# A change to a kernel

A Trainium2 kernel in Tile for eight cores. Each change is traced through the code before it is run; then its result is given, and at the end why.

## The inputs

From the reference program:

~~~python
kernel_name = 'mk_recurrent_d1_jaxref_r4_cca3bb'
~~~

The reference program's inputs, by name, type and shape, before any split over the cores:

~~~text
L0_attn_x: bfloat16 [4, 512, 512]
L0_attn_W_Q: bfloat16 [16, 512, 128]
L0_attn_W_K: bfloat16 [16, 512, 128]
L0_attn_W_V: bfloat16 [16, 512, 128]
L0_attn_W_O: bfloat16 [16, 128, 512]
L0_attn_b_Q: bfloat16 [16, 128]
L0_attn_b_K: bfloat16 [16, 128]
L0_attn_b_V: bfloat16 [16, 128]
L0_attn_b_O: bfloat16 [512]
L0_ffn_gate_w: bfloat16 [1408, 512]
L0_ffn_up_w: bfloat16 [1408, 512]
L0_ffn_down_w: bfloat16 [512, 1408]
L0_ffn_gate_s: bfloat16 [1408]
L0_ffn_up_s: bfloat16 [1408]
L0_ffn_down_s: bfloat16 [512]
~~~

## The kernel

This version passes the check below.

~~~python
import math
import concourse.bass as bass
import concourse.libnrt as libnrt
from concourse import mybir
from concourse.masks import make_identity
from concourse.replica_groups import get_dma_mask_from_physical
AF = mybir.ActivationFunctionType
ALU = mybir.AluOpType
AX = mybir.AxisListType
ET = mybir.EngineType
BF = mybir.dt.bfloat16
F32 = mybir.dt.float32
ALL = ("core_a", "core_b", "hbm")
NH = 8
NI = 176
NC_I = 11
SC = 1.0 / math.sqrt(128.0)
LO, HI = 1e-25, 1e20
def input_shard_spec():
    return {
        "L0_attn_x": (("core_a", "core_b"), None, None),
        "L0_attn_W_Q": ("hbm", None, None),
        "L0_attn_W_K": ("hbm", None, None),
        "L0_attn_W_V": ("hbm", None, None),
        "L0_attn_W_O": ("hbm", None, None),
        "L0_attn_b_Q": ("hbm", None),
        "L0_attn_b_K": ("hbm", None),
        "L0_attn_b_V": ("hbm", None),
        "L0_ffn_gate_w": (ALL, None),
        "L0_ffn_up_w": (ALL, None),
        "L0_ffn_down_w": (ALL, None),
        "L0_ffn_gate_s": (ALL,),
        "L0_ffn_up_s": (ALL,),
        "L0_ffn_down_s": (ALL,),
    }
def _target(arm, r):
    node = arm.pa.node_id
    lg = arm.logical - arm.logical % 8 + r
    pa = libnrt.PhysicalAddress.from_phys(libnrt.logical_to_physical_core_id(lg, node), node)
    return pa, get_dma_mask_from_physical(arm.pa.phys, pa.phys)
def _nbits(m):
    return bin(m).count("1")
def kernel(tc, ins, outs):
    nc = tc.nc
    I = {k[3:]: v for k, v in ins.items()}
    out = outs[0]
    x = I["attn_x"]
    with tc.sbuf_pool(name="const", bufs=1) as cp, tc.sbuf_pool(name="work", bufs=3) as wp, \
            tc.psum_pool(name="ps", bufs=2) as pp:
        x_sb = cp.tile([128, 4, 512], BF, name="x_sb")
        xm = cp.tile([128, 2, 512], BF, name="xm")
        vec = cp.tile([16, 128], BF, name="vec")
        gw = cp.tile([88, 2, 512], BF, name="gw")
        uw = cp.tile([88, 2, 512], BF, name="uw")
        raw = cp.tile([128, 2, 4, 176], BF, name="raw")
        gub = cp.tile([128, 2, 176], BF, name="gub")
        dw = cp.tile([64, 1408], BF, name="dw")
        fsc = cp.tile([64, 1], BF, name="fsc")
        fsf = cp.tile([64, 1], F32, name="fsf")
        WQ = cp.tile([128, NH, 512], BF, name="WQ")
        WK = cp.tile([128, NH, 512], BF, name="WK")
        WV = cp.tile([128, NH, 512], BF, name="WV")
        WO = cp.tile([128, NH, 512], BF, name="WO")
        bO = cp.tile([128, 512], BF, name="bO")
        mine = cp.tile([128, 2112], BF, name="mine")
        every = cp.tile([128, 8, 2112], BF, name="every")
        xn = cp.tile([128, 4, 512], BF, name="xn")
        xnT = cp.tile([128, 4, 512], BF, name="xnT")
        xnTm = cp.tile([128, 4, 256], BF, name="xnTm")
        bVb = cp.tile([128, NH, 128], BF, name="bVb")
        acc = cp.tile([128, 4, 512], F32, name="acc")
        sp = cp.tile([128, 4, 512], BF, name="sp")
        srecv = cp.tile([128, 2, 512], BF, name="srecv")
        stot = cp.tile([128, 2, 512], BF, name="stot")
        yg = cp.tile([128, 2, 512], BF, name="yg")
        gr = cp.tile([128, 8, 2, 512], BF, name="gr")
        for t, eng in ((0, nc.sync), (3, nc.scalar), (1, nc.sync), (2, nc.sync)):
            eng.dma_start(out=x_sb[:, t, :], in_=x[0, 128 * t:128 * t + 128, :])
        for w, wname in ((gw, "ffn_gate_w"), (uw, "ffn_up_w")):
            nc.sync.dma_start(out=w[:], in_=I[wname].rearrange("(a p) d -> p a d", a=2))
        def wload(dst, name, lo, hi):
            nc.sync.dma_start(out=dst[:, lo:hi, :],
                              in_=I[name][lo:hi].rearrange("h (p c) e -> p h (c e)", p=128))
        for lo, hi in ((0, 1), (1, 2), (2, 4), (4, 6), (6, 7), (7, 8)):
            wload(WQ, "attn_W_Q", lo, hi)
            wload(WK, "attn_W_K", lo, hi)
            wload(WV, "attn_W_V", lo, hi)
            if lo == 0:
                for k, bname in enumerate(("attn_b_Q", "attn_b_K")):
                    nc.sync.dma_start(out=vec[8 * k:8 * k + 8, :], in_=I[bname][:, :])
                nc.sync.dma_start(out=bVb[:], in_=I["attn_b_V"].rearrange("(o h) e -> o h e", o=1).broadcast_to([128, NH, 128]))
                for k, sname in enumerate(("ffn_gate_s", "ffn_up_s")):
                    nc.sync.dma_start(out=gub[:, k, :],
                                      in_=I[sname].rearrange("(o i) -> o i", o=1).broadcast_to([128, 176]))
            if lo == 1:
                nc.sync.dma_start(out=dw[:], in_=I["ffn_down_w"][:, :])
            nc.sync.dma_start(out=WO[:, lo:hi, :], in_=I["attn_W_O"][lo:hi].rearrange("h e d -> e h d"))
        nc.sync.dma_start(out=bO[:], in_=I["attn_b_O"].rearrange("(o d) -> o d", o=1).broadcast_to([128, 512]))
        warm = cp.tile([128, 128], BF, name="warm")
        nc.vector.memset(warm[:], 0.0)
        tiny = cp.tile([128, 1], F32, name="tiny")
        nc.vector.memset(tiny[:], 1.0)
        mhalf = cp.tile([128, 1], F32, name="mhalf")
        nc.vector.memset(mhalf[:], -0.5)
        ident = cp.tile([128, 128], BF, name="ident")
        mv = cp.tile([128, 4, 2], F32, name="mv")
        rstd = cp.tile([128, 4], F32, name="rstd")
        ve = cp.tile([128, 4], F32, name="ve")
        nmean = cp.tile([128, 1], F32, name="nmean")
        bcol = cp.tile([128, 16], F32, name="bcol")
        stt = [cp.tile([128, 6], F32, name=f"st{t}") for t in range(3)]
        scr = cp.tile([128, 512], BF, name="scr")
        etiny = cp.tile([128, 2], F32, name="etiny")
        def warmup(n):
            pwm = pp.tile([128, 128], F32, name="z", bufs=1)
            for _ in range(n):
                nc.tensor.matmul(pwm[:], warm[:], warm[:], start=True, stop=True)
        def bn(t):
            nc.vector.bn_stats(stt[t][:], x_sb[:, t, :])
        def aggr(t):
            nc.vector.bn_aggr(mv[:, t, :], stt[t][:])
        def rsq(t):
            eng = nc.gpsimd if t in (1, 3) else nc.vector
            eng.tensor_scalar(out=ve[:, t:t + 1], in0=mv[:, t, 1:2], scalar1=1e-5, scalar2=None, op0=ALU.add)
            nc.gpsimd.tensor_tensor(out=rstd[:, t:t + 1], in0=ve[:, t:t + 1], in1=mhalf[:], op=ALU.pow)
        def apply(t):
            nc.vector.tensor_scalar(out=xn[:, t, :], in0=x_sb[:, t, :], scalar1=mv[:, t, 0:1],
                                    scalar2=rstd[:, t:t + 1], op0=ALU.subtract, op1=ALU.mult)
        def act_mean(t):
            nc.scalar.activation(scr[:], x_sb[:, t, :], AF.Copy, scale=1.0 / 512, accum_out=mv[:, t, 0:1])
            nc.scalar.mul(nmean[:], mv[:, t, 0:1], -1.0 / math.sqrt(512.0))
        def act_var(t):
            nc.scalar.activation(scr[:], x_sb[:, t, :], AF.Square, bias=nmean[:], scale=1.0 / math.sqrt(512.0),
                                 accum_out=mv[:, t, 1:2])
        pxs = {}
        def xtr(t):
            px = pxs[t] = (pp.tile([128, 4, 128], BF, name="pt") if t in (0, 3) else
                           pp.tile([128, 4, 128], BF, name="z", bufs=1))
            xv = xn[:, t, :].rearrange("p (d c) -> p d c", c=4)
            for c in range(4):
                nc.tensor.transpose(px[:, c, :], xv[:, :, c], ident[:])
        def xev(t, eng):
            (nc.vector.tensor_copy if eng == "v" else nc.scalar.copy)(out=xnT[:, :, 128 * t:128 * t + 128], in_=pxs[t][:])
        p0 = {}
        def proj0(t):
            lo, hi = 128 * t, 128 * t + 128
            for nm, W in (("q", WQ), ("k", WK), ("v", WV)):
                if nm not in p0:
                    p0[nm] = pp.tile([128, 512], F32, name="s", bufs=3)
                for c in range(4):
                    w, xx = W[:, 0, 128 * c:128 * c + 128], xnT[:, c, lo:hi]
                    if nm == "v":
                        w, xx = xx, w
                    nc.tensor.matmul(p0[nm][:, lo:hi], w, xx, start=c == 0, stop=c == 3)
        pgu = [pp.tile([128, 4, 256], BF, name="pj") for _ in range(2)]
        def gu_tr(k, a):
            wv = (gw, uw)[k][:, a, :].rearrange("p (d c) -> p d c", c=4)
            for c in range(4):
                nc.tensor.transpose(pgu[k][:, c, 88 * a:88 * a + 88], wv[:, :, c], ident[0:88, 0:88])
        def gu_ev(k):
            nc.scalar.copy(out=raw[:, k, :, :], in_=pgu[k][:, :, 0:176])
        def gu_scale(k):
            nc.gpsimd.tensor_tensor(out=mine[:, 704 * k:704 * k + 704].rearrange("p (c i) -> p c i", c=4),
                                    in0=raw[:, k, :, :], in1=gub[:, k, :].unsqueeze(1).broadcast_to([128, 4, 176]),
                                    op=ALU.mult)
        with tc.manual_schedule(engines={ET.PE, ET.DVE, ET.Activation, ET.Pool}):
            nc.scalar.activation(etiny[:, 0:1], tiny[:], AF.Exp)
            make_identity(nc, ident[:])
            cap = cp.tile([128, 128], BF, name="cap")
            nc.gpsimd.memset(cap[:], 3e38)
            nc.gpsimd.affine_select(out=cap[:], in_=cap[:], pattern=[[1, 128]], compare_op=ALU.is_ge, fill=0.0,
                                    base=0, channel_multiplier=-1)
            warmup(36)
            act_mean(3)
            bn(0)
            aggr(0)
            rsq(0)
            bn(1)
            aggr(1)
            rsq(1)
            apply(0)
            act_var(3)
            rsq(3)
            gu_tr(0, 0)
            xtr(0)
            bn(2)
            xev(0, "a")
            gu_tr(0, 1)
            gu_tr(1, 0)
            gu_tr(1, 1)
            apply(1)
            aggr(2)
            rsq(2)
            mask = cp.tile([128, 512], BF, name="mask")
            nc.gpsimd.memset(mask[:], 0.0)
            nc.gpsimd.affine_select(out=mask[:, 384:512], in_=mask[:, 384:512], pattern=[[-1, 128]],
                                    compare_op=ALU.is_ge, fill=1e30, base=0, channel_multiplier=1)
            pid_p = nc.gpsimd.partition_id()
            half_p = pid_p % 2
            nc.gpsimd.dma_start(out=fsc[:], in_=I["ffn_down_s"].rearrange("(p a) -> p a", a=1))
            nc.gpsimd.dma_start(out=xm[:], in_=x[0, bass.ds(half_p * 256, 256), :].rearrange("(t p) d -> p t d", p=128))
            xtr(1)
            proj0(0)
            xev(1, "a")
            apply(3)
            xtr(3)
            proj0(1)
            xev(3, "a")
            gu_ev(0)
            gu_ev(1)
            apply(2)
            xtr(2)
            pv = pp.tile([128, 16], BF, name="pt")
            nc.tensor.transpose(pv[:], vec[:], ident[0:16, 0:16])
            xev(2, "v")
            proj0(3)
            nc.vector.tensor_scalar(out=bcol[:, 0:8], in0=pv[:, 0:8], scalar1=SC, scalar2=None, op0=ALU.mult)
            nc.vector.tensor_copy(out=bcol[:, 8:16], in_=pv[:, 8:16])
            proj0(2)
        def ffn_scale():
            gu_scale(0)
            gu_scale(1)
            nc.gpsimd.tensor_copy(out=fsf[:], in_=fsc[:])
            dv = dw[:].rearrange("p (r i) -> p r i", r=8)
            for lo, hi, i0, i1 in ((0, 1024, 0, 128), (1024, 1408, 128, 176)):
                nc.gpsimd.tensor_scalar(out=ds_[:, lo:hi].rearrange("p (r i) -> p r i", r=8), in0=dv[:, :, i0:i1],
                                        scalar1=fsf[:], scalar2=None, op0=ALU.mult)
        def ffn_down():
            pw = pp.tile([128, NC_I, 64], BF, name="pt")
            for c in range(NC_I):
                nc.tensor.transpose(pw[:, c, :], ds_[:, 128 * c:128 * c + 128], ident[0:64, 0:64])
            nc.scalar.copy(out=mine[:, 1408:2112].rearrange("p (c h) -> p c h", c=NC_I), in_=pw[:])
        ds_ = cp.tile([64, 1408], BF, name="ds_")
        ffn_scale()
        with tc.collective(replica_groups=[list(range(8))], shared_outs=[every[:], srecv[:], gr[:]], sems=5) as cc:
            sW, sS, sA, sB, sC = cc.sems
            ev = every
            left = cp.tile([128, 2, 4, 384], BF, name="left")
            ones = cp.tile([128, 1], BF, name="ones")
            nc.gpsimd.memset(ones[:], 1.0)
            ri = cp.tile([128, 4 * NH], F32, name="ri")
            TOFF = (0, 512, 896, 1152)
            st_ = {h: {} for h in range(NH)}
            def proj_q(h):
                pq = pp.tile([128, 512], F32, name="pj")
                for c in range(4):
                    nc.tensor.matmul(pq[:], WQ[:, h, 128 * c:128 * c + 128], xnT[:, c, :], start=c == 0, stop=c == 3)
                return pq
            def evac_q(h, pq):
                QT = wp.tile([128, 512], BF, name="QT")
                nc.scalar.activation(QT[:], pq[:], AF.Identity, bias=bcol[:, h:h + 1], scale=SC)
                st_[h]["QT"] = QT
            def proj_k(h):
                pk = pp.tile([128, 512], F32, name="pj")
                for c in range(4):
                    nc.tensor.matmul(pk[:], WK[:, h, 128 * c:128 * c + 128], xnT[:, c, :], start=c == 0, stop=c == 3)
                evac_k(h, pk)
            def evac_k(h, pk):
                KT = wp.tile([128, 512], BF, name="KT")
                nc.scalar.activation(KT[:], pk[:], AF.Identity, bias=bcol[:, 8 + h:9 + h])
                st_[h]["KT"] = KT
            def proj_v(h):
                pvv = pp.tile([128, 4, 128], F32, name="pj")
                for t in range(4):
                    for c in range(4):
                        nc.tensor.matmul(pvv[:, t, :], xnT[:, c, 128 * t:128 * t + 128],
                                         WV[:, h, 128 * c:128 * c + 128], start=c == 0, stop=c == 3)
                evac_v(h, pvv[:])
            def evac_v(h, pvv):
                V = st_[h]["V"] = wp.tile([128, 4, 128], BF, name="V")
                nc.vector.tensor_tensor(out=V[:], in0=pvv, in1=bVb[:, h, :].unsqueeze(1).broadcast_to([128, 4, 128]), op=ALU.add)
            def scores(h, js):
                d = st_[h]
                if "PT" not in d:
                    d["PT"] = wp.tile([128, 1280], BF, name="PT", bufs=2)
                PT = d["PT"]
                o0, o1 = TOFF[js[0]], TOFF[js[-1]] + 512 - 128 * js[-1]
                ps = pp.tile([128, 512], F32, name="s", bufs=3)
                for j in js:
                    n = 512 - 128 * j
                    o = TOFF[j] - o0
                    nc.tensor.matmul(ps[:, o:o + n], d["KT"][:, 128 * j:128 * j + 128], d["QT"][:, 128 * j:512],
                                     start=True, stop=True)
                nc.scalar.activation(PT[:, o0:o1], ps[:, 0:o1 - o0], AF.Exp)
                for j in js:
                    nc.vector.tensor_tensor(out=PT[:, TOFF[j]:TOFF[j] + 128], in0=PT[:, TOFF[j]:TOFF[j] + 128],
                                            in1=cap[:], op=ALU.min)
            def sums(h, eng=nc.gpsimd):
                PT = st_[h]["PT"]
                sm = st_[h]["sm"] = wp.tile([128, 384], BF, name="sm", bufs=2)
                eng.tensor_tensor(out=sm[:], in0=PT[:, 128:512], in1=PT[:, 512:896], op=ALU.add)
                eng.tensor_tensor(out=sm[:, 128:384], in0=sm[:, 128:384], in1=PT[:, 896:1152], op=ALU.add)
                eng.tensor_tensor(out=sm[:, 256:384], in0=sm[:, 256:384], in1=PT[:, 1152:1280], op=ALU.add)
            def rowsum(h):
                pr = pp.tile([128, 4], F32, name="pt")
                for i in range(4):
                    if "sm" not in st_[h]:
                        for j in range(i + 1):
                            o = TOFF[j] + 128 * (i - j)
                            nc.tensor.matmul(pr[:, i:i + 1], st_[h]["PT"][:, o:o + 128], ones[:], start=j == 0, stop=j == i)
                        continue
                    src = st_[h]["sm"][:, 128 * i - 128:128 * i] if i else st_[h]["PT"][:, 0:128]
                    nc.tensor.matmul(pr[:, i:i + 1], src, ones[:], start=True, stop=True)
                nc.vector.reciprocal(ri[:, 4 * h:4 * h + 4], pr[:])
            def pvmm(h):
                d = st_[h]
                pz = pp.tile([128, 512], F32, name="z", bufs=1)
                for j in range(4):
                    n = 512 - 128 * j
                    nc.tensor.matmul(pz[:, 128 * j:512], d["V"][:, j, :], d["PT"][:, TOFF[j]:TOFF[j] + n],
                                     start=j == 0, stop=j == 3)
                d["zT"] = wp.tile([128, 512], BF, name="zT", bufs=2)
                nc.scalar.copy(out=d["zT"][:], in_=pz[:])
            def w_o(h, ts, r=None, tag="pt", aside=False):
                for t in ts:
                    pw = pp.tile([128, 512], F32, name=tag, bufs=None if tag == "pt" else 1)
                    nc.tensor.matmul(pw[:], st_[h]["zT"][:, 128 * t:128 * t + 128], WO[:, h, :], start=True, stop=True)
                    dst = (sp if h == NH - 1 else acc)[:, t, :]
                    sc = 1.0 if r is None else r[:, 4 * h + t:4 * h + t + 1]
                    if aside:
                        tmp = wp.tile([128, 512], F32, name="tmp", bufs=2)
                        nc.scalar.activation(tmp[:], pw[:], AF.Copy, scale=sc)
                        nc.gpsimd.tensor_tensor(out=dst, in0=tmp[:], in1=acc[:, t, :], op=ALU.add)
                    elif h == 0:
                        nc.vector.tensor_scalar(out=dst, in0=pw[:], scalar1=sc, scalar2=None, op0=ALU.mult)
                    else:
                        nc.vector.scalar_tensor_tensor(out=dst, in0=pw[:], scalar=sc, in1=acc[:, t, :], op0=ALU.mult, op1=ALU.add)
            def safe_attention():
                POFF = (0, 128, 384, 768)
                QT, KT, P, PT, V, zT = (cp.tile(sh, BF, name="safe_" + nm) for nm, sh in (
                    ("QT", [128, 512]), ("KT", [128, 512]), ("P", [128, 1280]), ("PT", [128, 1280]),
                    ("V", [128, 4, 128]), ("zT", [128, 512])))
                mn, rs, rc = (cp.tile([128, 4], F32, name="safe_" + nm) for nm in ("mn", "rs", "rc"))
                nc.vector.memset(acc[:], 0.0)
                with tc.For_i(0, NH, 1) as h:
                    wq, wk, wv, wo, bv = (w[:, bass.ds(h, 1), :].rearrange("p o e -> p (o e)") for w in (WQ, WK, WV, WO, bVb))
                    bq, bk = bcol[:, bass.ds(h, 1)], bcol[:, bass.ds(h + 8, 1)]
                    for dst, w, bias, sc in ((QT, wq, bq, SC), (KT, wk, bk, 1.0)):
                        pq = pp.tile([128, 512], F32, name="pj")
                        for c in range(4):
                            nc.tensor.matmul(pq[:], w[:, 128 * c:128 * c + 128], xnT[:, c, :], start=c == 0, stop=c == 3)
                        nc.scalar.activation(dst[:], pq[:], AF.Identity, bias=bias, scale=sc)
                    pvv = pp.tile([128, 4, 128], F32, name="pj")
                    for t in range(4):
                        for c in range(4):
                            nc.tensor.matmul(pvv[:, t, :], xnT[:, c, 128 * t:128 * t + 128], wv[:, 128 * c:128 * c + 128],
                                             start=c == 0, stop=c == 3)
                    nc.vector.tensor_tensor(out=V[:], in0=pvv[:], in1=bv.unsqueeze(1).broadcast_to([128, 4, 128]), op=ALU.add)
                    for i in range(4):
                        n = 128 * (i + 1)
                        ps = pp.tile([128, 512], F32, name="s", bufs=3)
                        nc.tensor.matmul(ps[:, :n], QT[:, 128 * i:128 * i + 128], KT[:, :n], start=True, stop=True)
                        nc.vector.scalar_tensor_tensor(out=ps[:, :n], in0=ps[:, :n], scalar=-1.0, in1=mask[:, 512 - n:512],
                                                       op0=ALU.mult, op1=ALU.add)
                        nc.vector.tensor_reduce(out=mn[:, i:i + 1], in_=ps[:, :n], op=ALU.min, axis=AX.X)
                        nc.scalar.activation(P[:, POFF[i]:POFF[i] + n], ps[:, :n], AF.Exp, bias=mn[:, i:i + 1], scale=-1.0,
                                             accum_out=rs[:, i:i + 1])
                    nc.vector.reciprocal(rc[:], rs[:])
                    for i in range(4):
                        n = 128 * (i + 1)
                        nc.vector.tensor_scalar(out=P[:, POFF[i]:POFF[i] + n], in0=P[:, POFF[i]:POFF[i] + n],
                                                scalar1=rc[:, i:i + 1], scalar2=None, op0=ALU.mult)
                    for js in ((0, 1), (2, 3)):
                        o0, o1 = TOFF[js[0]], TOFF[js[-1]] + 512 - 128 * js[-1]
                        pa = pp.tile([128, 1024], BF, name="pt")
                        for j in js:
                            for i in range(j, 4):
                                o = TOFF[j] - o0 + 128 * (i - j)
                                nc.tensor.transpose(pa[:, o:o + 128], P[:, POFF[i] + 128 * j:POFF[i] + 128 * j + 128], ident[:])
                        nc.vector.tensor_copy(out=PT[:, o0:o1], in_=pa[:, 0:o1 - o0])
                    pz = pp.tile([128, 512], F32, name="s", bufs=3)
                    for j in range(4):
                        nc.tensor.matmul(pz[:, 128 * j:512], V[:, j, :], PT[:, TOFF[j]:TOFF[j] + 512 - 128 * j],
                                         start=j == 0, stop=j == 3)
                    nc.scalar.copy(out=zT[:], in_=pz[:])
                    for t in range(4):
                        pw = pp.tile([128, 512], F32, name="pt")
                        nc.tensor.matmul(pw[:], zT[:, 128 * t:128 * t + 128], wo, start=True, stop=True)
                        nc.vector.tensor_tensor(out=acc[:, t, :], in0=pw[:], in1=acc[:, t, :], op=ALU.add)
                nc.vector.tensor_copy(out=sp[:], in_=acc[:])
                nc.scalar.activation(etiny[:, 1:2], tiny[:], AF.Silu)
            ok = cp.tile([128, 2, 4 * NH], F32, name="ok")
            okb = cp.tile([128, 1], BF, name="okb")
            flag = cp.tile([1, 1], mybir.dt.int32, name="flag")
            def check_a():
                nc.vector.tensor_scalar(out=ok[:, 0, :], in0=ri[:], scalar1=LO, scalar2=None, op0=ALU.is_ge)
                nc.vector.scalar_tensor_tensor(out=ok[:, 1, :], in0=ri[:], scalar=HI, in1=ok[:, 0, :], op0=ALU.is_le, op1=ALU.mult)
                nc.vector.tensor_reduce(out=okb[:], in_=ok[:, 1, :], op=ALU.min, axis=AX.X)
            def check_b():
                pf = pp.tile([1, 1], F32, name="pt")
                nc.tensor.matmul(pf[:], okb[:], ones[:], start=True, stop=True)
                nc.vector.tensor_scalar(out=flag[:], in0=pf[:], scalar1=127.5, scalar2=None, op0=ALU.is_lt)
                return flag
            with tc.manual_schedule(engines={ET.PE, ET.DVE, ET.Activation}):
                evac_q(0, p0["q"])
                evac_k(0, p0["k"])
                evac_v(0, p0["v"][:].rearrange("p (t e) -> p t e", t=4))
                evac_q(1, proj_q(1))
                scores(0, (0,))
                scores(0, (1,))
                proj_k(1)
                scores(0, (2, 3))
                proj_v(1)
            sums(0, nc.vector)
            for h in range(1, NH - 1):
                scores(h, (0,))
                scores(h, (1,))
                if h > 1:
                    w_o(h - 2, (2,), ri)
                evac_q(h + 1, proj_q(h + 1))
                scores(h, (2, 3))
                sums(h)
                if h > 1:
                    w_o(h - 2, (3,), ri)
                pvmm(h - 1)
                proj_k(h + 1)
                rowsum(h - 1)
                if h == 2:
                    ffn_down()
                    nW = cc.remote_dma_broadcast_einops(every[:], mine[:], remote_sem=sW, repeat="R p f -> S p R f")
                w_o(h - 1, (0,), ri)
                proj_v(h + 1)
                w_o(h - 1, (1,), ri)
                if h == 5:
                    cc.wait_inc(sW, nW, acquire=[every[:]])
                    nc.gpsimd.tensor_copy(out=xnTm[:], in_=xnT[:, :, bass.ds(half_p * 256, 256)])
                    for k in range(2):
                        for q in range(4):
                            o = 704 * k + 176 * q + 128
                            nc.gpsimd.tensor_copy(out=left[:, k, q, :].rearrange("p (r j) -> p r j", r=8), in_=ev[:, :, o:o + 48])
            hds = [cp.tile([128, NC_I, 128], BF, name=f"hd{t}") for t in range(2)]
            def gu_mm(tt, g, k):
                tk = slice(128 * tt, 128 * tt + 128)
                cs = range(4 * g, min(4 * g + 4, NC_I))
                pd = pp.tile([128, 512], F32, name="s", bufs=3) if k == 0 else \
                    pp.tile([128, 512], F32, name="pj" if tt == 0 else "pt")
                for n, c in enumerate(cs):
                    for q in range(4):
                        wt = (ev[:, c, 704 * k + 176 * q:704 * k + 176 * q + 128] if c < 8
                              else left[:, k, q, 128 * (c - 8):128 * (c - 7)])
                        nc.tensor.matmul(pd[:, 128 * n:128 * n + 128], wt, xnTm[:, q, tk], start=q == 0, stop=q == 3)
                return pd
            def gu_act(tt, g, pg):
                w = 128 * min(4, NC_I - 4 * g)
                sg = wp.tile([128, 512], BF, name="sg")
                nc.scalar.activation(sg[:, :w], pg[:, :w], AF.Silu)
                return sg
            def gu_mul(tt, g, pu, sg):
                n = min(4, NC_I - 4 * g)
                nc.vector.tensor_tensor(out=hds[tt][:, 4 * g:4 * g + n, :].rearrange("p c t -> p (c t)"), in0=pu[:, :128 * n],
                                        in1=sg[:, :128 * n], op=ALU.mult)
            def gate_up(tt, g):
                pg, pu = gu_mm(tt, g, 0), gu_mm(tt, g, 1)
                gu_mul(tt, g, pu, gu_act(tt, g, pg))
            PIECES = (((0, 512),), ((0, 256), (256, 512)))
            SEMS = ((sA,), (sB, sC))
            def dn_mm(tt, c0, c1, pdn, cs=range(NC_I)):
                for c in cs:
                    nc.tensor.matmul(pdn[:, :c1 - c0], hds[tt][:, c, :],
                                     ev[:, c0 // 64:c1 // 64, 1408 + 64 * c:1408 + 64 * c + 64],
                                     start=c == 0, stop=c == NC_I - 1)
            def dn_ev(tt, c0, c1, pdn):
                w = c1 - c0
                gg = wp.tile([128, 512], BF, name="gg")
                nc.scalar.activation(gg[:, :w], pdn[:, :w], AF.Silu)
                nc.vector.tensor_tensor(out=yg[:, tt, c0:c1], in0=gg[:, :w], in1=stot[:, tt, c0:c1], op=ALU.mult)
                nc.vector.tensor_tensor(out=gr[:, 0, tt, c0:c1], in0=yg[:, tt, c0:c1], in1=xm[:, tt, c0:c1], op=ALU.add)
            def send(tt):
                ov = out.rearrange("b (s t p) d -> t p (b s) d", s=2, t=2)[tt]
                for arm in tc.SwitchCoreId([ET.Pool, ET.SP], n=128):
                    me = arm.logical % 8
                    if not me and tt:
                        for c0, c1 in PIECES[tt]:
                            nc.sync.dma_start(out=ov[:, 0, c0:c1], in_=gr[:, 0, tt, c0:c1])
                    for (c0, c1), sem in zip(PIECES[tt], SEMS[tt]):
                        if me:
                            pa, m = _target(arm, 0)
                            cc.remote_dma_fused([bass.RemoteDMATransfer(
                                dma_engine_mask=m, srcs=[yg[:, tt, c0:c1], xm[:, tt, c0:c1]],
                                dsts=[bass.Dst(gr[:, me, tt, c0:c1], rid=pa.rid, pnc=pa.pnc, write_sem=sem.sem)], alu_op=1)])
                        else:
                            yo = gr[:, tt:, tt, c0:c1]
                            tot = 0
                            for r in range(1, 8):
                                pa, _ = _target(arm, r)
                                tot += _nbits(get_dma_mask_from_physical(pa.phys, arm.pa.phys))
                            cc.wait_inc(sem, tot, acquire=[yo])
                            nc.sync.dma_start(out=ov[:, tt:, c0:c1], in_=yo)
            L = NH - 1
            with tc.manual_schedule(engines={ET.PE, ET.DVE, ET.Activation}):
                scores(L, (0,))
                scores(L, (1,))
                w_o(L - 2, (2,), ri)
                pg0 = gu_mm(0, 0, 0)
                scores(L, (2, 3))
                w_o(L - 2, (3,), ri)
                pvmm(L - 1)
                rowsum(L - 1)
                nc.scalar.activation(etiny[:, 1:2], ri[:, 4 * L - 1:4 * L], AF.Silu)
                pu0 = gu_mm(0, 0, 1)
                w_o(L - 1, (0,), ri)
                rowsum(L)
                sg0 = gu_act(0, 0, pg0)
                pvmm(L)
                w_o(L - 1, (1,), ri)
                check_a()
                pg1 = gu_mm(0, 1, 0)
                w_o(L - 1, (2,), ri)
                w_o(L - 1, (3,), ri, "z", True)
                sg1 = gu_act(0, 1, pg1)
                flag = check_b()
                gu_mul(0, 0, pu0, sg0)
                pu1 = gu_mm(0, 1, 1)
                w_o(L, (2,), ri)
                w_o(L, (0,), ri, "z", True)
                pg2 = gu_mm(0, 2, 0)
                sg2 = gu_act(0, 2, pg2)
                w_o(L, (3,), ri)
                w_o(L, (1,), ri, "pt", True)
                gu_mul(0, 1, pu1, sg1)
                pu2 = gu_mm(0, 2, 1)
                gu_mul(0, 2, pu2, sg2)
                bad = nc.values_load(flag[:], min_val=0, max_val=1,
                                     skip_runtime_bounds_check_because="flag is the result of a comparison")
                pd0 = pp.tile([128, 512], F32, name="z", bufs=1)
                with tc.If(bad == 1, preferred_fallthrough_block=False) as branch:
                    safe_attention()
                    dn_mm(0, 0, 512, pd0)
                with branch.Else():
                    dn_mm(0, 0, 512, pd0)
            spb = cp.tile([128, 2, 512], BF, name="spb")
            for arm in tc.SwitchCoreId([ET.Pool], n=128):
                me = arm.logical % 8
                pa, m = _target(arm, me ^ 1)
                oh = 1 - (me & 1)
                cc.remote_dma(srecv[:], sp[:, 2 * oh:2 * oh + 2, :], remote_sem=sS, pid=pa.pnc, routing_id=pa.rid,
                              dma_engine_mask=m)
                cc.wait_inc(sS, _nbits(m), acquire=[srecv[:]])
            for t in range(2):
                own = sp[:, bass.ds(half_p * 2 + t, 1), :].rearrange("p t d -> p (t d)")
                nc.gpsimd.tensor_tensor(out=spb[:, t, :], in0=own, in1=bO[:], op=ALU.add)
            nc.vector.tensor_tensor(out=stot[:], in0=spb[:], in1=srecv[:], op=ALU.add)
            dn_ev(0, 0, 512, pd0)
            send(0)
            for g in range(3):
                gate_up(1, g)
            pds = [pp.tile([128, 512], F32, name="pj") if k % 2 else pp.tile([128, 512], F32, name="s", bufs=3) for k in range(4)]
            with tc.manual_schedule(engines={ET.PE, ET.DVE, ET.Activation}):
                for k, cs in ((0, range(8)), (1, range(5)), (0, range(8, NC_I)), (1, range(5, NC_I))):
                    dn_mm(1, 128 * k, 128 * k + 128, pds[k], cs)
                    if cs[-1] == NC_I - 1:
                        dn_ev(1, 128 * k, 128 * k + 128, pds[k])
                for k in range(2, 4):
                    dn_mm(1, 128 * k, 128 * k + 128, pds[k])
                    dn_ev(1, 128 * k, 128 * k + 128, pds[k])
            send(1)
~~~

## The check

Each version is built for the chip and then run in the instruction-level simulator with its race detector on. The run must end, and the outputs must be finite and agree with the reference within bounds. A version can fail by a data race, a semaphore race, a deadlock, NaN or inf, wrong values, a read of memory that it has not written, or a refusal by the build. The simulator fills memory that was never written with NaN and refuses most reads of bytes that still belong to an earlier tile. Tile gives a tile its slot at its first write; tiles of one tag take their slots in the order in which the code first writes them, while other ready work may be reordered; a deadlock over slots is found when the kernel is built.

## Change 1, to the kernel above

~~~diff
--- before.py
+++ after.py
@@ -94,7 +94,9 @@
                                       in_=I[sname].rearrange("(o i) -> o i", o=1).broadcast_to([128, 176]))
             if lo == 1:
                 nc.sync.dma_start(out=dw[:], in_=I["ffn_down_w"][:, :])
-            nc.sync.dma_start(out=WO[:, lo:hi, :], in_=I["attn_W_O"][lo:hi].rearrange("h e d -> e h d"))
+            if lo in (0, 1, 2, 6):
+                lo = min(lo, 4)
+                nc.sync.dma_start(out=WO[:, lo:hi, :], in_=I["attn_W_O"][lo:hi].rearrange("h e d -> e h d"))
         nc.sync.dma_start(out=bO[:], in_=I["attn_b_O"].rearrange("(o d) -> o d", o=1).broadcast_to([128, 512]))
         warm = cp.tile([128, 128], BF, name="warm")
         nc.vector.memset(warm[:], 0.0)
~~~

### Trace

1. The diff has one hunk, in the weight-loading loop.
   - It replaces the unconditional WO `dma_start` with one guarded by `if lo in (0, 1, 2, 6):`.
   - Inside the guard it rebinds `lo = min(lo, 4)` before slicing `WO[:, lo:hi, :]` and `I["attn_W_O"][lo:hi]`.
   - It touches the SBUF tile `WO` ([128, 8, 512] bf16, pool `const`, bufs=1) and its DRAM source. No tag, PSUM bank, explicit semaphore or tile shape changes.

2. Does rebinding `lo` disturb other uses of it? The calls `wload(WQ, ...)`, `wload(WK, ...)`, `wload(WV, ...)` and the tests `if lo == 0` and `if lo == 1` all stand before the new guard in the body. The next trip takes a fresh pair from the tuple, and `wload` has its own parameters `lo, hi`. The rebinding reaches only the WO line, so this closes.

3. The loop run by hand over `((0, 1), (1, 2), (2, 4), (4, 6), (6, 7), (7, 8))`:
   - (0, 1): guard true, lo = 0, loads head 0.
   - (1, 2): guard true, lo = 1, loads head 1.
   - (2, 4): guard true, lo = 2, loads heads 2 and 3.
   - (4, 6): guard false, nothing is loaded.
   - (6, 7): guard true, lo = min(6, 4) = 4, hi = 7, loads heads 4, 5 and 6.
   - (7, 8): 7 is not in (0, 1, 2, 6), nothing is loaded.

   The union is heads 0 to 6. Before the change the last trip wrote `WO[:, 7:8, :]`; now no trip does.

4. Is the merged DMA legal? The destination `WO[:, 4:7, :]` is [128, 3, 512], and `attn_W_O[4:7].rearrange("h e d -> e h d")` has the same shape: 128 rows outermost, 3 heads, 512 contiguous elements. The outermost dimension is 128 on both sides. By the Trainium skill's page on DMA, one descriptor moves one contiguous run, so this is 128 · 3 = 384 runs over 16 engines, 24 each, far below 65,535. The operand is legal.

5. Do heads 4 and 5, which now arrive on a later trip, lose their ordering? `w_o(4, ...)` and `w_o(5, ...)` read `WO[:, h, :]` as a matmul operand. Those bytes are written by the merged DMA, which stands earlier in the code, so Tile derives the read-after-write wait. The sync queue carries the later loads without waiting on PE work, so no cycle forms. The cost is a later start at most.

6. Could another line write head 7 of `WO`? The allocation is `WO = cp.tile([128, NH, 512], BF, name="WO")`, with no memset after it. Every other mention is a read: `WO[:, h, :]` in `w_o`, and `w[:, bass.ds(h, 1), :]` for WO in `safe_attention`. The collective's `shared_outs` are `every`, `srecv` and `gr`, so no peer writes it. Columns 7·512 to 8·512 of the tile, 1024 bytes on each of 128 partitions, stay unwritten.

7. Is head 7 read on the ordinary path? `L = NH - 1` is 7. The schedule that follows it contains `w_o(L, (2,), ri)`, `w_o(L, (0,), ri, "z", True)`, `w_o(L, (3,), ri)` and `w_o(L, (1,), ri, "pt", True)`, none of them under a condition. Each issues `nc.tensor.matmul(pw[:], st_[h]["zT"][...], WO[:, h, :], start=True, stop=True)` with h = 7. All four read the unwritten block as the moving operand, on every core. The `tc.If(bad == 1, ...)` comes later and cannot skip them.

8. What follows the read? Other slices of `WO` are written, so the tile has its slot and a build need not fail for want of a writer. The simulator fills unwritten memory with NaN, so `pw` would carry NaN into `sp[:, t, :]` through `dst = (sp if h == NH - 1 else acc)`, then into `srecv`, `stot`, `yg` and the output. The NaN is the consequence; the primary fault is the read of memory never written, met at the first `w_o(L, (2,), ri)`.

9. Does the safety branch hide it? `check_a` tests only `ri`, which comes from `rowsum` and not from WO, so the flag does not react. Were `safe_attention` taken, its trip h = 7 would read the same unwritten block.

10. Weighing: the rebinding, the merged transfer's legality and the ordering of heads 4 to 6 all close. The lost load of head 7 does not close, and it is met on every core and every schedule. The forecast is a failure by reading never-written SBUF in `w_o` for head 7, with NaN downstream as its visible effect.

Verdict before the run: it reads memory that it has not written, or goes out of bounds (chance of passing: 2 in 100).

### Result

The version read memory that it had not written, or went out of bounds.

~~~text
concourse.bass_interp.WorkerFailure: Worker process crashed during simulation: 1 (exit code 1), 2 (exit code 1), 3 (exit code 1), 4 (exit code 1), 5 (exit code 1), 6 (exit code 1), 7 (exit code 1), 8 (exit code 1)
Worker 1 raised RuntimeError: Attempt to read data for sbuf tensor WO_116 (id: 19) accessed memory that's uninitialized
(The other workers' errors are in this exception's `raised`, and on stderr.)
~~~

## Trying a fix

Steps 3, 6 and 7 already found this fault. The message's `WO_116` is the tile `WO`; its head 7 block has no writer once trip (7, 8) fails the guard, and `w_o(L, (2,), ri)` reads it. A repair has to load head 7 while keeping fewer, merged WO loads.

~~~diff
--- before.py
+++ after.py
@@ -95,5 +95,5 @@
             if lo == 1:
                 nc.sync.dma_start(out=dw[:], in_=I["ffn_down_w"][:, :])
-            if lo in (0, 1, 2, 6):
+            if lo in (0, 1, 2, 7):
                 lo = min(lo, 4)
                 nc.sync.dma_start(out=WO[:, lo:hi, :], in_=I["attn_W_O"][lo:hi].rearrange("h e d -> e h d"))
~~~

With 7 in the guard, the trips load heads 0, 1, 2 to 3 and, in the last trip, `min(7, 4)` to 8, so heads 4 to 7 are each written once. The transfer is [128, 4, 512], 512 runs over 16 engines, and `WO` keeps its size. Heads 4 to 6 arrive one trip later, but every reader stands after the loop and waits for the load. No second fault is seen behind the first, since the other tiles are untouched. Chance of passing: 95 in 100.

The patched version passed the check.

The run confirms that loading head 7 ends the uninitialized read; which slice and reader stopped the workers rests on the code, and the patched version was not run on a chip. The patch cures the fault and keeps four `WO` transfers in place of six. It gives up early issue of heads 4 to 6, now behind trip (7, 8)'s `wload` calls. Setting `hi` to 8 on trip (6, 7) would also mend it.

## Why change 1 failed

The rule comes from the check: SBUF never written may as a rule not be read by a plain matmul such as those of `w_o`. Before the change the unconditional load on trip (7, 8) wrote `WO[:, 7:8, :]`, and Tile ordered the matmuls of `w_o(L, ...)` behind it.

A chip would be harmed too (not run): by the code, head 7's output projection would multiply whatever SBUF held and feed `sp` and the output.

The trace in hindsight. Step 3 decided it: its union of heads 0 to 6 shows the missing block, and steps 6 and 7 close the search for another writer and show the unconditional read. Recounted, the six trips, 128 · 3 = 384 runs, 24 per engine, and 1024 bytes per partition all hold. The result settles step 8's choice between the read and the NaN after it: the simulator stops at the read. It also bears out that the build gives a program. The patched version's union is 0 to 7, and it passed.

To carry over. When a change merges or filters trips of a load loop, list each trip's (lo, hi) and check that their union still covers every index that later code reads and nothing else writes before that. Moving one bound without the other can drop a block.
